# A change to a kernel

A Trainium2 kernel in raw Bass. Each change is traced through the code before it is run; then its result is given, and at the end why.

## The inputs

The reference program's inputs, by name, type and shape:

~~~text
x: float32 [16, 64, 256]
ctx_2048: float32 [16, 64, 256]
mask_BxS2_ik0: int32 [16, 64]
mask_Bx1xSxS2_ff0: float32 [16, 1, 64, 64]
L0_xattn_Wn: float32 [64, 64]
L0_xattn_bn: float32 [64]
L0_xattn_Wm: float32 [64, 64]
L0_xattn_bm: float32 [64]
L0_xattn_Wl: float32 [64, 64]
L0_xattn_bl: float32 [64]
L0_xattn_Wo: float32 [64, 64]
L0_xattn_bo: float32 [64]
L1_xattn_w_q: float32 [256, 256]
L1_xattn_w_k: float32 [256, 256]
L1_xattn_w_v: float32 [256, 256]
L1_xattn_w_o: float32 [256, 256]
L1_xattn_alpha: float32 []
L2_xattn_q_w: float32 [256, 256]
L2_xattn_q_b: float32 [256]
L2_xattn_kv_w: float32 [256, 512]
L2_xattn_kv_b: float32 [512]
L2_xattn_out_w: float32 [256, 256]
L2_xattn_out_b: float32 [256]
L2_xattn_postnorm_w: float32 [256]
L2_xattn_mlp_w1: float32 [256, 1024]
L2_xattn_mlp_b1: float32 [1024]
L2_xattn_mlp_w2: float32 [1024, 256]
L2_xattn_mlp_b2: float32 [256]
L3_xattn_Wq: float32 [256, 256]
L3_xattn_bq: float32 [256]
L3_xattn_Wk: float32 [256, 64]
L3_xattn_bk: float32 [64]
L3_xattn_Wv: float32 [256, 64]
L3_xattn_bv: float32 [64]
L3_xattn_Wo: float32 [256, 256]
L3_xattn_bo: float32 [256]
L3_xattn_gamma: float32 [256]
L3_xattn_beta: float32 [256]
~~~

## The kernel

This version passes the check below. Parts that the changes do not touch are left out, as marked.

~~~python
from contextlib import ExitStack
import concourse.bass as bass
from concourse import mybir
F32 = mybir.dt.float32
I32 = mybir.dt.int32
ALU = mybir.AluOpType
ACT = mybir.ActivationFunctionType
AX = mybir.AxisListType
P = 128
B, S, H = 16, 64, 256
KT = H // P
SLOTS = 2
TILES = B * S // P
TRIPS = TILES // SLOTS
BT = P // S
L2_HEADS, L2_D = 16, 16
# ... lines 17 to 19 left out
KVH, GROUPS, L3_D = 8, 4, 8
# ... lines 21 to 26 left out
ROWS = {"l1_alpha": 1, "l2_vb": H, "l2_ob": H, "mlp_b2": H, "l3_bv": KVH * L3_D, "l3_bo": H, "l3_gamma": H, "l3_beta": H}
# ... lines 28 to 30 left out
def each_trip(engine, body):
    body(0)
    with engine.Fori(1, TRIPS - 1) as i:
        body(i)
    body(TRIPS - 1)
def is_first(i):
    return isinstance(i, int) and i == 0
def is_last(i):
    return isinstance(i, int) and i == TRIPS - 1
def reached(i, k):
    return UNITS // UT * i + (k // UT + 1)
def spread(ap, axis, n):
    shape = list(ap.shape)
    return ap.unsqueeze(axis).broadcast_to(shape[:axis] + [n] + shape[axis:])
def build(nc, a, out, dump=None):
    ctx = ExitStack()
    with ctx:
        phase_memory = [ctx.enter_context(ExitStack())]
        phase_sems = []
        def sb(name, shape, dt=F32):
            return ctx.enter_context(nc.sbuf_tensor(name, shape, dt))
        def tb(name, shape):
            return phase_memory[0].enter_context(nc.sbuf_tensor(name, shape, F32))
# ... lines 54 to 59 left out
        def sem(name):
            phase_sems.append(nc.alloc_semaphore(name=name))
            return phase_sems[-1]
        def sems(name, n):
            return [sem(f"{name}{k}") for k in range(n)]
        bank = [ctx.enter_context(nc.psum_tensor(f"bank{k}", [P, 512], F32)) for k in range(8)]
        ident = sb("ident", [P, P])
        columns = sb("columns", [P, sum(COLUMNS.values())])
        rows_in = sb("rows_in", [P, sum(ROWS.values())])
# ... lines 69 to 71 left out
        kvh_mask = column("kvh_mask")
        rsqrt_power = sb("rsqrt_power", [P, 2])
        l0_eps = sb("l0_eps", [P, 2])
        l2_eps = sb("l2_eps", [P, 1])
        l3_eps = sb("l3_eps", [P, 1])
        scratch = sb("scratch", [P, 1])
        l0_wn = sb("l0_wn", [P, P])
        l0_wm = sb("l0_wm", [P, P])
        l0_first = sb("l0_first", [P, P + S + S + 1 + 2])
# ... lines 81 to 84 left out
        l0_wol = sb("l0_wol", [P, P])
        l0_bias = sb("l0_bias", [P, S])
        l1_weights = sb("l1_weights", [P, 4, KT, H])
        l1_wk, l1_wq, l1_wv, l1_woT = (l1_weights[:, n, :, :] for n in range(4))
        l1_kq = sb("l1_kq", [P, KT, H])
        l1_vo = sb("l1_vo", [P, KT, H])
        l1_alpha = row("l1_alpha")
        squares = sb("squares", [P, 6, KT, H])
# ... lines 93 to 97 left out
        mlp_w1 = sb("mlp_w1", [P, KT, FF])
        mlp_w2 = sb("mlp_w2", [P, FT, H])
        l3_kvw = sb("l3_kvw", [P, KT, P + S])
        l3_wk, l3_wv = l3_kvw[:, :, 0:P], l3_kvw[:, :, P:P + S]
        key_flags = sb("key_flags", [P, B, S], I32)
        key_bias = sb("key_bias", [P, B, L2_KEYS])
        ff_mask = sb("ff_mask", [P, B, S])
        qz = sb("qz", [P, SLOTS, KT, BT, 2, S])
        sc = sb("sc", [P, UT, QUARTERS, P])
        pT = sb("pT", [P, UT, QUARTERS, P])
        nmax = sb("nmax", [P, UT, KVH])
        rsum = sb("rsum", [P, SLOTS, H])
        attT = sb("attT", [P, SLOTS, H])
        ones2 = sb("ones2", [P, 2, 2, L2_D])
        ones3 = sb("ones3", [P, 2, 2, 2 * L3_D])
        res = sb("res", [P, SLOTS, H])
        hT = sb("hT", [P, TILES, KT, BT, 2, S])
        k3T = sb("k3T", [P, TILES, BT, S])
        v3 = sb("v3", [P, B, QUARTERS // 2, 4, 2 * L3_D])
        x2tok = sb("x2tok", [P, TILES, H])
        x3tok = sb("x3tok", [P, TILES, H])
        yT = sb("yT", [P, KT, TILES * P])
# ... lines 120 to 123 left out
        middle_loads = [
# ... lines 125 to 135 left out
        middle_in = nc.alloc_semaphore(name="middle_in")
        late_in = nc.alloc_semaphore(name="late_in")
        early_in = sem("early_in")
        blocks_in = sem("blocks_in")
        blocks_zeroed = sem("blocks_zeroed")
        zeroed = sem("zeroed")
        w_made = sem("w_made")
        w_kept = sem("w_kept")
        ones_made = sem("ones_made")
        powers_made = sem("powers_made")
        tail_zeroed = sem("tail_zeroed")
# ... lines 147 to 154 left out
        mn = tb("mn", [P, SLOTS, BT, H])
        mm = tb("mm", [P, SLOTS, H])
        vp0 = tb("vp0", [P, SLOTS, KT, BT, S])
        p0 = tb("p0", [P, UNITS0, KT, H])
# ... lines 159 to 164 stand in the diff
        with_eps = sems("with_eps_l0_", SLOTS)
        moments_made, rstd_made = sems("moments_made", SLOTS), sems("rstd_made", SLOTS)
        normed_made = sems("normed_made", SLOTS)
        xT_made, cT_made = sems("xT_made", SLOTS), sems("cT_made", SLOTS)
        xT_kept, cT_kept = sems("xT_kept", SLOTS), sems("cT_kept", SLOTS)
        vp_made, vp_kept = sems("vp_made", SLOTS), sems("vp_kept", SLOTS)
        m_made, m_kept = sems("m_made", SLOTS), sems("m_kept", SLOTS)
# ... lines 172 to 177 left out
        b_l1 = ((bank[1], bank[2]), (bank[3], bank[0]))
        l1_made, l1_kept = sem("l1_made"), sem("l1_kept")
        with nc.Block() as block:
            @block.sync
            def _(sp):
                for dst, src in loads:
                    sp.dma_start(dst, src).then_inc(early_in, 16)
                def trip(i):
                    for u in range(SLOTS):
                        n = SLOTS * i + u
                        if not is_first(i):
                            sp.wait_ge(normed_made[u], 2 * i)
                        if not is_first(i):
                            sp.wait_ge(xT_made[u], i)
                        if not is_first(i):
                            sp.wait_ge(cT_made[u], i)
                        if not is_first(i):
                            sp.wait_ge(vp_made[u], i)
                        sp.dma_start(x_ring[:, u, :], a["x"][n, :, :]).then_inc(x_in[u], 16)
                        sp.dma_start(c_ring[:, u, :], a["ctx"][n, :, :]).then_inc(c_in[u], 16)
                    if is_first(i):
                        sp.wait_ge(blocks_zeroed, 2)
                        for w, name in ((l0_wn, "l0_wnT"), (l0_wm, "l0_wmT")):
                            for b in range(BT):
                                sp.dma_start(w[b * S:(b + 1) * S, b * S:(b + 1) * S], a[name]).then_inc(blocks_in, 16)
                        for dst, src in middle_loads:
                            sp.dma_start(dst, src).then_inc(middle_in, 16)
                    if is_last(i):
                        for dst, src in late_loads:
                            sp.dma_start(dst, src).then_inc(late_in, 16)
                each_trip(sp, trip)
            @block.gpsimd
            def _(pool):
                nc.gpsimd.memset(l0_wn[:, :], 0.0).then_inc(blocks_zeroed, 1)
                nc.gpsimd.memset(l0_wm[:, :], 0.0).then_inc(blocks_zeroed, 1)
                nc.gpsimd.memset(rsqrt_power[:, :], -0.5).then_inc(powers_made, 1)
                nc.gpsimd.memset(l0_eps[:, :], L0_EPS).then_inc(powers_made, 1)
                nc.gpsimd.memset(l2_eps[:, :], H * RMS_EPS).then_inc(powers_made, 1)
                nc.gpsimd.memset(l3_eps[:, :], LN_EPS).then_inc(powers_made, 1)
                nc.gpsimd.memset(mn[:, :, :, :], 0.0).then_inc(zero0, 1)
                pool.wait_ge(powers_made, 4)
                def trip(i):
                    for u in range(SLOTS):
                        pool.wait_ge(moments_made[u], i + 1)
                        nc.gpsimd.tensor_tensor(rstd[:, u, :], moments[:, u, :, 1], l0_eps[:, :], ALU.add).then_inc(with_eps[u], 1)
                        pool.wait_ge(with_eps[u], i + 1)
                        nc.gpsimd.tensor_tensor(rstd[:, u, :], rstd[:, u, :], rsqrt_power[:, :], ALU.pow).then_inc(rstd_made[u], 1)
                each_trip(pool, trip)
                nc.gpsimd.memset(key_bias[:, :, :], 0.0).then_inc(tail_zeroed, 1)
                nc.gpsimd.memset(v3[:, :, :, :, :], 0.0).then_inc(tail_zeroed, 1)
            @block.tensor
            def _(pe):
                pe.wait_ge(early_in, 16 * len(loads))
                nc.tensor.matmul(bank[0][:, 0:S], l0_wl2, l0_woT, start=True, stop=True).then_inc(w_made, 1)
# ... lines 232 to 238 stand in the diff
                    pe.wait_ge(x_in[u], 16 * (i + 1))
                    if u or not is_first(i):
                        pe.wait_ge(xT_kept[v], before)
# ... lines 242 to 245 left out
                    if u or not is_first(i):
                        pe.wait_ge(cT_kept[v], before)
# ... lines 248 to 250 left out
                    if u or not is_first(i):
                        pe.wait_ge(vp_kept[v], before)
# ... lines 253 to 256 left out
                def project(i, u):
# ... lines 258 to 260 left out
                    if u or not is_first(i):
                        pe.wait_ge(m_kept[v], before)
# ... lines 263 to 265 left out
                def scores(i, k):
                    u, b = k // BT, k % BT
                    pe.wait_ge(m_kept[u], i + 1)
                    if k >= 2 or not is_first(i):
                        pe.wait_ge(p0_made[(k - 2) % UNITS0], i + 1 if k >= 2 else i)
                    for t in range(KT):
                        last = nc.tensor.matmul(b_s0[k % 2][:, t * H:(t + 1) * H], mn[:, u, b, t * P:(t + 1) * P],
# ... lines 273 to 283 left out
                def values(i, k):
                    u, b = k // BT, k % BT
                    pe.wait_ge(p0T_kept[k], i + 1)
                    pe.wait_ge(vp_kept[u], i + 1)
                    if k >= 1 or not is_first(i):
                        pe.wait_ge(o0_kept[(k - 1) % UNITS0], i + 1 if k >= 1 else i)
                    for t in range(KT):
                        for s in range(KT):
# ... lines 292 to 297 stand in the diff
                        scores(i, k + 2)
                    elif after:
                        scores(i + 1, k + 2 - UNITS0)
                    if after and k % BT == 1:
# ... lines 302 to 305 left out
                        turn(i + 1, 0)
                    if k == 0:
                        prepare(i, 1)
# ... lines 309 to 317 stand in the diff
                        scores(i, 1)
                        turn(i, 0)
# ... lines 320 to 339 stand in the diff
                    act.wait_ge(cT_made[u], i + 1)
                    nc.scalar.copy(hT[:, n, :, :, 0, :], b_cT[:, 0:H].rearrange("p (k b s) -> p k b s", k=KT, b=BT))\
                        .then_inc(cT_kept[u], 1)
# ... lines 343 to 345 left out
                    nc.scalar.copy(vp0[:, u, :, :, :], b_vp[:, 0:H].rearrange("p (k b s) -> p k b s", k=KT, b=BT))\
                        .then_inc(vp_kept[u], 1)
                def keep_projected(i, u):
# ... lines 349 to 351 left out
                    for b in range(BT):
                        rows = slice(b * S, (b + 1) * S)
                        nc.scalar.activation(mn[rows, u, b, :], b_m[rows, 0:H], ACT.Identity, bias=l0_bn[rows, 0:1])
                    nc.scalar.activation(mm[:, u, :], b_m[:, H:2 * H], ACT.Identity, bias=l0_bm[:, 0:1])\
                        .then_inc(m_kept[u], 1)
                def exps(i, k):
# ... lines 358 to 362 left out
                    for t in range(KT):
                        last = nc.scalar.activation(p0[:, k, t, :], b_s0[k % 2][:, t * H:(t + 1) * H], ACT.Exp,
                                                    bias=nmax0[:, k, t:t + 1], accum_out=sum0[:, k, t:t + 1])
                    last.then_inc(p0_made[k], 1)
                def slot(i, k):
                    after = not is_last(i)
# ... lines 369 to 388 left out
                act.wait_ge(l1_made, 1)
                for m in range(KT):
                    nc.scalar.mul(l1_kq[:, m, :], b_l1[0][m][:, H:2 * H], 1.0 / 16).then_inc(l1_kept, 1)
                act.wait_ge(l1_made, 2)
                for m in range(KT):
                    nc.scalar.copy(l1_vo[:, m, :], b_l1[1][m][:, H:2 * H]).then_inc(l1_kept, 1)
            @block.vector
            def _(dve):
# ... lines 397 to 421 left out
                def normalise(i, u):
# ... lines 423 to 425 left out
                    for j, ring in enumerate((x_ring, c_ring)):
                        nc.vector.tensor_scalar(normed[:, u, j, :], ring[:, u, :], moments[:, u, j, 0:1],
                                                rstd[:, u, j:j + 1], ALU.subtract, ALU.mult).then_inc(normed_made[u], 1)
                def keep_x(i, u):
# ... lines 430 to 432 left out
                    nc.vector.tensor_tensor(xT0[:, u, :, :, :].rearrange("p k b s -> p (k b) s"),
                                            b_xT[:, 0:H].rearrange("p (n s) -> p n s", s=S),
                                            spread(l0_bias[:, :], 1, KT * BT), ALU.add).then_inc(xT_kept[u], 1)
# ... lines 436 to 444 left out
                def finish(i, k):
# ... lines 446 to 450 left out
                    for t in range(KT):
                        last = nc.vector.scalar_tensor_tensor(
                            out=hT[:, SLOTS * i + u, t, b, 1, :], in0=b_o0[:, t * S:(t + 1) * S],
                            scalar=rsum0[:, k, t:t + 1], in1=xT0[:, u, t, b, :], op0=ALU.mult, op1=ALU.add)
                    last.then_inc(o0_kept[k], 1)
                def slot(i, k):
                    after = not is_last(i)
# ... lines 458 to 496 left out
        zero1 = sem("zero1")
        biases_scaled, key_bias_made = sem("biases_scaled"), sem("key_bias_made")
# ... lines 499 to 505 left out
        d1_made, x2_kept = sems("d1_made", SLOTS), sems("x2_kept", SLOTS)
# ... lines 507 to 509 left out
        with nc.Block() as block:
            @block.sync
            def _(sp):
                def trip(i):
                    for u in range(SLOTS):
                        if not is_first(i):
                            sp.wait_ge(v3_made[u], i)
                        sp.dma_start(c_ring1[:, u, :, :, :], hT[:, SLOTS * i + u, :, :, 0, :]).then_inc(c1_in[u], 16)
                        if not is_first(i):
                            sp.wait_ge(s1_made[u], i)
                        sp.dma_start(x_ring1[:, u, :, :, :], hT[:, SLOTS * i + u, :, :, 1, :]).then_inc(x1_in[u], 16)
                each_trip(sp, trip)
            @block.gpsimd
            def _(pool):
                nc.gpsimd.memset(p1[:, :, :], 0.0).then_inc(zero1, 1)
            @block.tensor
            def _(pe):
                def project(i, u):
                    v = 1 - u
                    before = i + 1 if u else i
                    pe.wait_ge(c1_in[u], 16 * (i + 1))
                    if u or not is_first(i):
# ... lines 532 to 572 left out
                def values(i, u):
                    pe.wait_ge(p1T_kept[u], i + 1)
                    pe.wait_ge(vp1_kept[u], i + 1)
                    if u or not is_first(i):
                        pe.wait_ge(x2_kept[1 - u], i + 1 if u else i)
# ... lines 578 to 581 left out
                pe.wait_ge(middle_in, 16 * len(middle_loads))
                def trip(i):
# ... lines 584 to 592 left out
                    if not is_last(i):
# ... lines 594 to 596 left out
                    if not is_last(i):
# ... lines 598 to 600 left out
            @block.scalar
            def _(act):
# ... lines 603 to 612 left out
                def keep_l3(i, u):
                    act.wait_ge(k3_made[u], i + 1)
                    nc.scalar.activation(k3T[:, SLOTS * i + u, :, :], b_k3[:, 0:P].rearrange("p (b s) -> p b s", b=BT),
                                         ACT.Identity, bias=l3_bk[:, 0:1]).then_inc(k3_kept[u], 1)
                def exps(i, u):
# ... lines 618 to 620 left out
                    for b in range(BT):
                        rows = slice(b * S, (b + 1) * S)
                        last = nc.scalar.activation(p1[rows, u, rows], b_s1[u][rows, rows], ACT.Exp,
# ... lines 624 to 630 left out
                act.wait_ge(middle_in, 16 * len(middle_loads))
                nc.scalar.mul(l2_qb, l2_qb, 1.0 / L2_D).then_inc(biases_scaled, 1)
                nc.scalar.mul(l3_bq, l3_bq, L3_D ** -0.5).then_inc(biases_scaled, 1)
                def trip(i):
# ... lines 635 to 642 left out
                    if not is_last(i):
# ... lines 644 to 646 left out
                    if not is_last(i):
                        exps(i + 1, 0)
                each_trip(act, trip)
            @block.vector
            def _(dve):
# ... lines 652 to 657 left out
                def scale(i, u):
# ... lines 659 to 661 left out
                    nc.vector.tensor_scalar(p1[:, u, :], p1[:, u, :], rsum1[:, u:u + 1], l1_alpha[:, 0:1],
                                            ALU.mult, ALU.mult).then_inc(p1_scaled[u], 1)
# ... lines 664 to 673 left out
                def finish(i, u):
                    dve.wait_ge(d1_made[u], i + 1)
                    nc.vector.tensor_tensor(hT[:, SLOTS * i + u, :, :, 1, :],
                                            b_d1[:, 0:H].rearrange("p (k b s) -> p k b s", k=KT, b=BT),
                                            hT[:, SLOTS * i + u, :, :, 1, :], ALU.add).then_inc(x2_kept[u], 1)
                dve.wait_ge(middle_in, 16 * len(middle_loads))
                def trip(i):
# ... lines 681 to 688 left out
                    if not is_last(i):
# ... lines 690 to 692 left out
                    if not is_last(i):
                        scale(i + 1, 0)
                each_trip(dve, trip)
                dve.wait_ge(late_in, 16 * len(late_loads))
                nc.vector.tensor_scalar(key_bias[:, :, 0:S], key_flags[:, :, :], 0, MASKED,
                                        ALU.is_equal, ALU.mult).then_inc(key_bias_made, 1)
        next_phase()
        ring = tb("ring", [P, SLOTS, KT, BT, 2, S])
        x_flat = tb("x_flat", [P, SLOTS, KT, BT, S])
        kz = tb("kz", [P, SLOTS, KT, QUARTERS, BT * L2_KEYS])
        keys2 = tb("keys2", [P, SLOTS, KT, BT * L2_KEYS])
        v2 = tb("v2", [P, SLOTS, BT, L2_HEADS // 2, 4, L2_D])
        sq = tb("sq", [P, SLOTS, H])
        ssq = tb("ssq", [P, SLOTS])
        rms = tb("rms", [P, SLOTS])
        zero2 = sem("zero2")
        ring2_in = sems("ring2_in", SLOTS)
        k2_made, q2_made, v2_made = sems("k2_made", SLOTS), sems("q2_made", SLOTS), sems("v2_made", SLOTS)
        k2_kept, q2_kept, v2_kept = sems("k2_kept", SLOTS), sems("q2_kept", SLOTS), sems("v2_kept", SLOTS)
        s2_made, s2_kept = sems("s2_made", UT), sems("s2_kept", UT)
        p2_made, p2T_made, p2T_kept = sems("p2_made", UT), sems("p2T_made", UT), sems("p2T_kept", UT)
        o2_made, att_made = sems("o2_made", SLOTS), sems("att_made", SLOTS)
        x2tok_made, x2tok_kept = sems("x2tok_made", SLOTS), sems("x2tok_kept", SLOTS)
# ... lines 716 to 723 left out
        b_s2 = (bank[3], bank[4])
        b_o2 = (bank[6], bank[2])
        with nc.Block() as block:
            @block.sync
            def _(sp):
                def trip(i):
                    for u in range(SLOTS):
                        if not is_first(i):
                            sp.wait_ge(x2tok_made[u], i)
                        sp.dma_start(ring[:, u, :, :, :, :], hT[:, SLOTS * i + u, :, :, :, :]).then_inc(ring2_in[u], 16)
                        sp.dma_start(x_flat[:, u, :, :, :], hT[:, SLOTS * i + u, :, :, 1, :]).then_inc(ring2_in[u], 16)
                each_trip(sp, trip)
            @block.gpsimd
            def _(pool):
                nc.gpsimd.memset(qz[:, :, :, :, :, :], 0.0).then_inc(zero2, 1)
                nc.gpsimd.memset(v2[:, :, :, :, :, :], 0.0).then_inc(zero2, 1)
                def mask_keys(i, u, m):
                    if m == 0:
                        pool.wait_ge(k2_kept[u], i + 1)
                        if not is_first(i):
                            pool.wait_ge(s2_made[UT - 1], reached(i, UT * (u + 1) - 1 - UNITS))
                    nc.gpsimd.tensor_tensor(kz[:, u, m, :, :], spread(keys2[:, u, m, :], 1, QUARTERS),
                                            spread(quarter_mask[:, :], 2, H), ALU.mult).then_inc(kz_made[u], 1)
                def rms_of(i, u):
                    pool.wait_ge(ssq_made[u], i + 1)
                    nc.gpsimd.tensor_tensor(rms[:, u:u + 1], ssq[:, u:u + 1], l2_eps[:, :], ALU.add).then_inc(with_eps[u], 1)
                    pool.wait_ge(with_eps[u], i + 1)
                    nc.gpsimd.tensor_tensor(rms[:, u:u + 1], rms[:, u:u + 1], rsqrt_power[:, 0:1], ALU.pow)\
                        .then_inc(rms_made[u], 1)
                def trip(i):
                    if is_first(i):
                        for u in range(SLOTS):
                            for m in range(KT):
                                mask_keys(i, u, m)
                    if not is_last(i):
                        mask_keys(i + 1, 0, 0)
                    if not is_first(i):
                        rms_of(i - 1, 1)
                    if not is_last(i):
                        mask_keys(i + 1, 0, 1)
                        mask_keys(i + 1, 1, 0)
                    rms_of(i, 0)
                    if not is_last(i):
                        mask_keys(i + 1, 1, 1)
                each_trip(pool, trip)
                rms_of(TRIPS - 1, 1)
            @block.tensor
            def _(pe):
                def project_keys(i, u):
                    pe.wait_ge(ring2_in[u], 32 * (i + 1))
                    if u or not is_first(i):
                        pe.wait_ge(v2_kept[1 - u], i + u)
                    for m in range(KT):
                        for k in range(KT):
                            last = nc.tensor.matmul(b_kv2[:, m * H:(m + 1) * H], l2_kw[:, k, m * P:(m + 1) * P],
                                                    ring[:, u, k, :, :, :], start=(k == 0), stop=(k == KT - 1))
                    last.then_inc(k2_made[u], 1)
                def project_queries(i, u):
                    if u or not is_first(i):
                        pe.wait_ge(x2tok_kept[1 - u], i + u)
                    for m in range(KT):
                        for k in range(KT):
                            last = nc.tensor.matmul(b_qx2[:, m * P:(m + 1) * P], l2_qw[:, k, m * P:(m + 1) * P],
                                                    ring[:, u, k, :, 1, :], start=(k == 0), stop=(k == KT - 1))
                    last.then_inc(q2_made[u], 1)
                def project_values(i, u):
                    pe.wait_ge(k2_kept[u], i + 1)
                    for b in range(BT):
                        for k in range(KT):
                            last = nc.tensor.matmul(b_kv2[:, b * H:(b + 1) * H], ring[:, u, k, b, :, :], l2_vw[:, k, :],
                                                    start=(k == 0), stop=(k == KT - 1))
                    last.then_inc(v2_made[u], 1)
                def stream(i, u):
                    pe.wait_ge(q2_kept[u], i + 1)
                    for k in range(KT):
                        last = nc.tensor.transpose(b_qx2[:, k * P:(k + 1) * P], x_flat[:, u, k, :, :], ident[:, :])
                    last.then_inc(x2tok_made[u], 1)
                def scores(i, k):
# ... lines 802 to 806 left out
                    nc.tensor.matmul(b_s2[k % 2][:, :], qz[:, u, m, b, :, :], kz[:, u, m, :, b * L2_KEYS:(b + 1) * L2_KEYS],
# ... lines 808 to 815 left out
                def values(i, k):
# ... lines 817 to 822 left out
                    for w, col in ((v2[:, u, b, :, :, :], 0), (None, H)):
# ... lines 824 to 905 left out
            def _(act):
                act.wait_ge(zero2, 2)
# ... lines 908 to 926 left out
                def keep_stream(i, u):
                    act.wait_ge(x2tok_made[u], i + 1)
# ... lines 929 to 999 left out
            def _(dve):
                dve.wait_ge(zero2, 2)
                def keep_values(i, u):
# ... lines 1003 to 1005 left out
                    for b in range(BT):
                        last = nc.vector.tensor_tensor(v2[:, u, b, :, 0:4:3, :],
                                                       b_kv2[:, b * H:(b + 1) * H].rearrange("p (h o d) -> p h o d", o=2, d=L2_D),
                                                       l2_vb[:, :].rearrange("p (h o d) -> p h o d", o=2, d=L2_D), ALU.add)
                    last.then_inc(v2_kept[u], 1)
                def maxima(i, k):
# ... lines 1012 to 1015 left out
                    nc.vector.tensor_tensor(sc[:, k % UT, :, :], b_s2[k % 2][:, :].rearrange("p (h n) -> p h n", h=QUARTERS),
                                            spread(key_bias[:, BT * (SLOTS * i + u) + b, :], 1, QUARTERS),
# ... lines 1018 to 1021 left out
                def normalise(i, u):
# ... lines 1023 to 1027 left out
                    nc.vector.tensor_tensor(attT[:, u, :], b_o2[u][:, 0:H], rsum[:, u, :], ALU.mult).then_inc(att_made[u], 1)
# ... lines 1029 to 1036 left out
                def rms_norm(i, u):
                    dve.wait_ge(rms_made[u], i + 1)
                    nc.vector.tensor_scalar(res[:, u, :], res[:, u, :], rms[:, u:u + 1], float(H) ** 0.5,
                                            ALU.mult, ALU.mult).then_inc(y_made[u], 1)
                def slot(i, k):
                    after = not is_last(i)
# ... lines 1043 to 1071 left out
                rms_norm(TRIPS - 1, 0)
                normalise(TRIPS - 1, 1)
                residual(TRIPS - 1, 1)
                rms_norm(TRIPS - 1, 1)
# ... lines 1076 to 1079 left out
        up_made, gelu_made = sems("up_made", UPS), sems("gelu_made", UPS)
        down_made, x3_kept = sems("down_made", SLOTS), sems("x3_kept", SLOTS)
        x2b_made = sem("x2b_made")
        chain3 = sem("chain3")
        b_down = (bank[4], bank[5])
        with nc.Block() as block:
            @block.gpsimd
            def _(pool):
                with pool.Fori(0, TILES) as n:
                    nc.gpsimd.tensor_tensor(x2tok[:, n, :], x2tok[:, n, :], mlp_b2[:, :], ALU.add).then_inc(x2b_made, 1)
            @block.tensor
            def _(pe):
                def trip(i):
                    for j in range(UPS):
                        if not is_first(i):
                            pe.wait_ge(gelu_made[j], i)
                        for f in range(2):
                            for k in range(KT):
                                last = nc.tensor.matmul(bank[j][:, f * TOK:(f + 1) * TOK],
                                                        mlp_w1[:, k, (2 * j + f) * P:(2 * j + f + 1) * P],
                                                        yT[:, k, bass.ds(i * TOK, TOK)], start=(k == 0), stop=(k == KT - 1))
                        last.then_inc(up_made[j], 1)
                    for u in range(SLOTS):
                        if not is_first(i):
                            pe.wait_ge(x3_kept[u], i)
                        for f in range(FT):
                            if u == 0 and f % 2 == 0:
                                pe.wait_ge(gelu_made[f // 2], i + 1)
                            last = nc.tensor.matmul(b_down[u][:, 0:H], gT[:, f, u * P:(u + 1) * P], mlp_w2[:, f, :],
                                                    start=(f == 0), stop=(f == FT - 1))
                        last.then_inc(down_made[u], 1)
                each_trip(pe, trip)
            @block.scalar
            def _(act):
                def trip(i):
                    for j in range(UPS):
                        act.wait_ge(up_made[j], i + 1)
                        if not is_first(i):
                            act.wait_ge(down_made[1], i)
                        for f in range(2):
                            last = nc.scalar.activation(gT[:, 2 * j + f, :], bank[j][:, f * TOK:(f + 1) * TOK],
                                                        ACT.Gelu_apprx_tanh, bias=mlp_b1[:, 2 * j + f:2 * j + f + 1])
                        last.then_inc(gelu_made[j], 1)
                each_trip(act, trip)
            @block.vector
            def _(dve):
                def trip(i):
                    for u in range(SLOTS):
                        dve.wait_ge(down_made[u], i + 1)
                        dve.wait_ge(x2b_made, SLOTS * i + u + 1)
                        nc.vector.tensor_tensor(x3tok[:, SLOTS * i + u, :], b_down[u][:, 0:H], x2tok[:, SLOTS * i + u, :],
                                                ALU.add).then_inc(x3_kept[u], 1)
                each_trip(dve, trip)
        next_phase()
        x3_ring = tb("x3_ring", [P, SLOTS, H])
        x3T = tb("x3T", [P, SLOTS, KT, P])
        k3z = tb("k3z", [P, SLOTS, BT, KVH, S])
        v3z = tb("v3z", [P, SLOTS, BT, QUARTERS // 2, 4, 2 * L3_D])
        stats3 = tb("stats3", [P, SLOTS, 6])
        moments3 = tb("moments3", [P, SLOTS, 2])
        rstd3 = tb("rstd3", [P, SLOTS])
        result = tb("result", [P, SLOTS, H])
        x3_in = sems("x3_in", SLOTS)
        k3z_made, v3z_made = sems("k3z_made", SLOTS), sems("v3z_made", SLOTS)
        x3T_made, x3T_kept = sems("x3T_made", SLOTS), sems("x3T_kept", SLOTS)
        q3_made, q3_kept = sems("q3_made", SLOTS), sems("q3_kept", SLOTS)
        s3_made, s3_kept, s3_less_max = sems("s3_made", UT), sems("s3_kept", UT), sems("s3_less_max", UT)
        p3_made, p3T_made, p3T_kept = sems("p3_made", UT), sems("p3T_made", UT), sems("p3T_kept", UT)
        o3_made, att3_made = sems("o3_made", SLOTS), sems("att3_made", SLOTS)
        wo3_made, wo3_kept = sems("wo3_made", SLOTS), sems("wo3_kept", SLOTS)
# ... lines 1150 to 1157 left out
        with nc.Block() as block:
            @block.sync
            def _(sp):
                def load(i, u):
                    if not is_first(i):
                        sp.wait_ge(x3T_made[u], i)
                    sp.dma_start(x3_ring[:, u, :], x3tok[:, SLOTS * i + u, :]).then_inc(x3_in[u], 16)
                def store(i, u):
                    sp.wait_ge(result_made[u], i + 1)
                    sp.dma_start(out[SLOTS * i + u, :, :], result[:, u, :]).then_inc(stored[u], 16)
                def trip(i):
                    if is_first(i):
                        load(i, 0)
                        load(i, 1)
                    if not is_last(i):
                        load(i + 1, 0)
                        load(i + 1, 1)
                    if not is_first(i):
                        store(i - 1, 0)
                        store(i - 1, 1)
                each_trip(sp, trip)
                store(TRIPS - 1, 0)
                store(TRIPS - 1, 1)
                for u in range(SLOTS):
                    sp.wait_ge(stored[u], 16 * TRIPS)
            @block.gpsimd
            def _(pool):
                def keys(i, u):
                    if not is_first(i):
                        pool.wait_ge(s3_made[UT - 1], reached(i, UT * (u + 1) - 1 - UNITS))
                    for b in range(BT):
                        last = nc.gpsimd.tensor_tensor(k3z[:, u, b, :, :], spread(k3T[:, SLOTS * i + u, b, :], 1, KVH),
                                                       spread(kvh_mask[:, :], 2, S), ALU.mult)
                    last.then_inc(k3z_made[u], 1)
                def values(i, u):
                    if not is_first(i):
                        pool.wait_ge(o3_made[u], i)
                    nc.gpsimd.tensor_copy(v3z[:, u, :, :, :, :].rearrange("p b j e f -> p (b j e f)"),
                                          v3[:, bass.ds(BT * (SLOTS * i + u), BT), :, :, :].rearrange("p b j g e -> p (b j g e)"))\
                        .then_inc(v3z_made[u], 1)
# ... lines 1198 to 1203 left out
                def less_max(i, k):
                    pool.wait_ge(nmax3_made[k % UT], reached(i, k))
                    s = sc[:, k % UT, :, :].rearrange("p h (g n) -> p (h g) n", g=2)
                    nc.gpsimd.tensor_tensor(s, s, spread(nmax[:, k % UT, :], 2, S), ALU.add).then_inc(s3_less_max[k % UT], 1)
                def slot(i, k):
                    after = not is_last(i)
# ... lines 1210 to 1215 left out
                    if after and k == 1:
                        keys(i + 1, 0)
# ... lines 1218 to 1221 left out
                    if after and k == 5:
                        keys(i + 1, 1)
                    if k == 7:
                        deviation(i, 0)
                def trip(i):
                    if is_first(i):
                        keys(i, 0)
                        less_max(i, 0)
                        values(i, 0)
                        less_max(i, 1)
                        less_max(i, 2)
                        keys(i, 1)
                        values(i, 1)
                    for k in range(UNITS):
                        slot(i, k)
                each_trip(pool, trip)
                deviation(TRIPS - 1, 1)
            @block.tensor
            def _(pe):
                def turn_stream(i, u):
                    pe.wait_ge(x3_in[u], 16 * (i + 1))
                    if u or not is_first(i):
                        pe.wait_ge(x3T_kept[1 - u], i + u)
                    for k in range(KT):
                        last = nc.tensor.transpose(b_x3T[:, k * P:(k + 1) * P], x3_ring[:, u, k * P:(k + 1) * P], ident[:, :])
# ... lines 1247 to 1256 left out
                def scores(i, k):
                    u, b, m = k // UT, k // KT % BT, k % KT
                    pe.wait_ge(q3_kept[u], i + 1)
                    pe.wait_ge(k3z_made[u], i + 1)
                    if k >= 2 or not is_first(i):
                        pe.wait_ge(s3_kept[(k - 2) % UT], reached(i, k - 2))
                    nc.tensor.matmul(b_s3[k % 2][:, :], qz[:, u, m, b, :, :], k3z[:, u, b, :, :], start=True, stop=True)\
# ... lines 1264 to 1271 left out
                def values(i, k):
                    u, b, m = k // UT, k // KT % BT, k % KT
                    pe.wait_ge(p3T_kept[k % UT], reached(i, k))
                    if k % UT == 0:
                        pe.wait_ge(v3z_made[u], i + 1)
# ... lines 1277 to 1297 left out
                def slot(i, k):
                    after = not is_last(i)
# ... lines 1300 to 1335 left out
            def _(act):
# ... lines 1337 to 1352 left out
                def exps(i, k):
                    act.wait_ge(s3_less_max[k % UT], reached(i, k))
                    nc.scalar.activation(sc[:, k % UT, :, :], sc[:, k % UT, :, :], ACT.Exp).then_inc(p3_made[k % UT], 1)
# ... lines 1356 to 1391 left out
            def _(dve):
# ... lines 1393 to 1403 left out
                def normalise(i, u):
# ... lines 1405 to 1409 left out
                    nc.vector.tensor_tensor(attT[:, u, :], b_o3[u][:, 0:H], rsum[:, u, :], ALU.mult).then_inc(att3_made[u], 1)
                def finish(i, u):
                    dve.wait_ge(wo3_made[u], i + 1)
                    nc.vector.tensor_tensor(res[:, u, :], b_end3[:, 0:H], x3tok[:, SLOTS * i + u, :], ALU.add).then_inc(wo3_kept[u], 1)
# ... lines 1414 to 1420 left out
                def deliver(i, u):
                    dve.wait_ge(rstd3_made[u], i + 1)
                    nc.vector.tensor_scalar(res[:, u, :], res[:, u, :], moments3[:, u, 0:1], rstd3[:, u:u + 1],
                                            ALU.subtract, ALU.mult).then_inc(centred[u], 1)
                    dve.wait_ge(centred[u], i + 1)
                    nc.vector.tensor_tensor(res[:, u, :], res[:, u, :], l3_gamma[:, :], ALU.mult).then_inc(scaled[u], 1)
# ... lines 1427 to 1460 left out
        if dump is not None:
            name, ap = dump
            taken = {"hT": hT, "k3T": k3T, "v3": v3, "x2tok": x2tok, "x3tok": x3tok, "yT": yT, "key_bias": key_bias}[name]
            dumped = sem("dumped")
            with nc.Block() as block:
                @block.sync
                def _(sp):
                    sp.dma_start(ap, taken[tuple([slice(None)] * len(taken.shape))]).then_inc(dumped, 16)
                    sp.wait_ge(dumped, 16)
# ... lines 1470 to 1519 left out
~~~

## The check

Each version is built for the chip and then run in the instruction-level simulator with its race detector on. The run must end, and the outputs must be finite and agree with the reference within bounds. A version can fail by a data race, a semaphore race, a deadlock, NaN or inf, wrong values, a read of memory that it has not written, or a refusal by the build. The simulator fills memory that was never written with NaN and refuses most reads of bytes that still belong to an earlier tile.

## Change 1, to the kernel above

~~~diff
--- before.py
+++ after.py
@@ -159,6 +159,7 @@
         p0T = tb("p0T", [P, UNITS0, KT, H])
         nmax0 = tb("nmax0", [P, UNITS0, KT])
         sum0 = tb("sum0", [P, UNITS0, KT])
+        warm = tb("warm", [P, 1])
         rsum0 = tb("rsum0", [P, UNITS0, KT])
         x_in, c_in = sems("x_in", SLOTS), sems("c_in", SLOTS)
         zero0 = sem("zero0")
@@ -232,7 +233,6 @@
                 nc.tensor.matmul(bank[1][:, 0:S], l0_bl.broadcast_to([S, P]), l0_woT,
                                  start=True, stop=True).then_inc(w_made, 1)
                 pe.wait_ge(w_kept, BT + 1)
-                pe.wait_ge(blocks_in, 16 * 2 * BT)
                 def prepare(i, u):
                     v = 1 - u
                     before = i + 1 if u else i
@@ -292,6 +292,18 @@
                             last = nc.tensor.matmul(b_o0[:, t * S:(t + 1) * S], p0T[:, k, s, t * P:(t + 1) * P],
                                                     vp0[:, u, s, b, :], start=(s == 0), stop=(s == KT - 1))
                     last.then_inc(o0_made[k], 1)
+                def products_for_l1():
+                    pe.wait_ge(middle_in, 16 * len(middle_loads))
+                    pe.wait_ge(xT_kept[SLOTS - 1], TRIPS)
+                    pe.wait_ge(cT_kept[SLOTS - 1], TRIPS)
+                    pe.wait_ge(vp_kept[SLOTS - 1], TRIPS)
+                    pe.wait_ge(m_kept[SLOTS - 1], TRIPS)
+                    for (w, v), banks in zip(((l1_wk, l1_wq), (l1_wv, l1_woT)), b_l1):
+                        for m in range(KT):
+                            for k in range(KT):
+                                last = nc.tensor.matmul(banks[m][:, H:2 * H], w[:, k, m * P:(m + 1) * P],
+                                                        v[:, k, :], start=(k == 0), stop=(k == KT - 1))
+                        last.then_inc(l1_made, 1)
                 def slot(i, k):
                     after = not is_last(i)
                     if k + 2 < UNITS0:
@@ -309,9 +321,12 @@
                     if after and k == BT:
                         prepare(i + 1, 0)
                     values(i, k)
+                    if is_last(i) and k == BT:
+                        products_for_l1()
                 def trip(i):
                     if is_first(i):
                         prepare(i, 0)
+                        pe.wait_ge(blocks_in, 16 * 2 * BT)
                         project(i, 0)
                         project(i, 1)
                         scores(i, 0)
@@ -320,20 +335,10 @@
                     for k in range(UNITS0):
                         slot(i, k)
                 each_trip(pe, trip)
-                pe.wait_ge(middle_in, 16 * len(middle_loads))
-                pe.wait_ge(xT_kept[SLOTS - 1], TRIPS)
-                pe.wait_ge(cT_kept[SLOTS - 1], TRIPS)
-                pe.wait_ge(vp_kept[SLOTS - 1], TRIPS)
-                pe.wait_ge(m_kept[SLOTS - 1], TRIPS)
-                for (w, v), banks in zip(((l1_wk, l1_wq), (l1_wv, l1_woT)), b_l1):
-                    for m in range(KT):
-                        for k in range(KT):
-                            last = nc.tensor.matmul(banks[m][:, H:2 * H], w[:, k, m * P:(m + 1) * P],
-                                                    v[:, k, :], start=(k == 0), stop=(k == KT - 1))
-                    last.then_inc(l1_made, 1)
             @block.scalar
             def _(act):
                 act.wait_ge(zero0, 1)
+                nc.scalar.activation(warm[:, :], mn[:, 0, 0, 0:1], ACT.Exp)
                 act.wait_ge(early_in, 16 * len(loads))
                 def prepare(i, u):
                     n = SLOTS * i + u
~~~

### Trace

1. The hunks in order.
 - Line 162: new phase tensor `warm`, [P, 1] F32, 4 bytes per partition.
 - Line 235: `pe.wait_ge(blocks_in, 16 * 2 * BT)` leaves the PE prologue.
 - After `values`: new function `products_for_l1`, with four `*_kept[1]` waits, `middle_in`, eight matmuls into columns H:2H of banks 1, 2, 3, 0, and two increments of `l1_made`.
 - In the PE `slot`: call of it when `is_last(i) and k == BT`.
 - In the PE `trip`: the `blocks_in` wait now follows `prepare(i, 0)`.
 - After `each_trip(pe, trip)`: the same products are removed.
 - Scalar prologue: an Exp from `mn[:, 0, 0, 0:1]` into `warm`.

2. Numbers. P=128, S=64, H=256, so KT=2, BT=2, TILES=8, SLOTS=2, TRIPS=4. Since `u, b = k // BT, k % BT`, four units per trip serve two slots; UNITS0 is 4. `each_trip` calls body(0), a loop over 1 and 2 with a non-int index, then body(3). `is_last` is true only for the int 3, so the new call is emitted once, in trip 3 slot 2.

3. The moved `blocks_in` wait. Who reads `l0_wn` and `l0_wm`? The sync queue fills four 64x64 blocks, each adding 16, giving 64 = 16 * 2 * BT, so the threshold still means all landed. In trip 0 the PE runs `prepare(0, 0)`, then the wait, then `project(0, 0)`. Does `prepare` read the two block matrices? Its matmul operands are left out. The printed parts show its products being xT, cT and vp: it waits `x_in[u]`, `xT_kept`, `cT_kept`, `vp_kept`. `project` is the one gated by `m_kept`, and its result is what the scalar engine turns into `mn` and `mm` with `l0_bn` and `l0_bm`, the matching names of `l0_wn` and `l0_wm`. The matrices are block diagonal over [b, s], and `b_m[rows, 0:H]` has those rows on partitions. The printed names place the reads in `project`, after the wait. Every later `prepare` and `project` follows it in the PE stream.

4. Did the old wait protect anything else by implication? The DMAs into `x_ring` and `c_ring` are issued before the blocks; `x_in[u]` is awaited on its own line. The constants have `early_in`, and `w_kept` is still awaited at BT + 1 before `prepare`. Nothing printed leaned on the removed wait.

5. Could moving it hang the start? The sync engine needs `blocks_zeroed` at 2, from two unconditional Pool memsets, and its trip 0 has no wait on the PE. The wait closes.

6. The moved products, deadlock first. In trip 3 slot 2 the PE has run `values(3, 2)`, then waits `middle_in`, `xT_kept[1]`, `cT_kept[1]`, `vp_kept[1]`, `m_kept[1]`, the last four at 4.
 - `middle_in`: issued by sync in trip 0 and needing nothing from trip 3.
 - `vp_kept[1]` at 4: `values(3, 2)` has u = 1 and already waits `vp_kept[u], i + 1`, which is 4.
 - `cT_kept[1]` at 4: the scalar code copies cT and increments `cT_kept[u]` before the `vp0` copy in the same function, on a strict FIFO engine. It follows from the previous item.
 - `m_kept[1]` at 4: `scores(3, 2)` waits `m_kept[u], i + 1` with u = 1. It runs in slot 0 of trip 3 through `scores(i, k + 2)`, so it is met.
 - `xT_kept[1]` at 4: needs `prepare(3, 1)` on the PE, which slot 0 runs by `if k == 0: prepare(i, 1)`, and `keep_x(3, 1)` on the vector engine.

7. Can `keep_x(3, 1)` sit behind something the PE issues only after the products? The vector `slot` is left out. `finish(3, 2)` reads `xT0[:, 1, t, b, :]`, which `keep_x(3, 1)` writes on the same engine, so a correct order places `keep_x(3, 1)` before `finish(3, 2)`. What remains on the PE after the products is slot 3: no scores, as k + 2 is 5 and `after` is false, and `values(3, 3)`; possibly a turn, whose placement is left out. The result of `values(3, 3)` is consumed by `finish(3, 3)`, after `finish(3, 2)`. No cycle appears.

8. Bank conflicts. Which banks are 0 to 3 in this phase? The table of `b_xT`, `b_cT`, `b_vp`, `b_m`, `b_s0`, `b_o0` is left out. The evidence: the old block waited on exactly xT, cT, vp and m being kept, and wrote four banks. `b_m` spans 0:2H, a full 2 KiB bank; each `b_s0` also spans 2H, a full bank, and there are two; the turned p0 needs at least one; `b_o0` one. With xT, cT and vp that is eight.

9. Could `b_o0` be among banks 0 to 3? In the old place nothing awaited `o0_kept[3]`, so the vector `finish(3, 3)` would have read that bank during the products; a PSUM collision is raised per bank and quadrant whatever the columns. The passing order therefore excludes `b_o0`. For the score banks and the turned-p0 bank the old place was shielded: `values(3, 3)` waits `p0T_kept[3]`. In the new place `p0T_kept[3]` may be pending while the products run, so sharing with the turned-p0 bank would now matter. Against it stands the four-for-four match of waits to banks. If all four names are separate banks, the remaining four are scores, turned p0 and output, none in 0 to 3.

10. Are the four banks quiet from then on? Their last fillings are `prepare(3, 1)` and the projection of slot 1 for trip 3, already kept by the waits in step 6. Slot 3 has `after` false, so no prepare or project for a next trip. Each start=True clears bits of a bank that holds no open group; the data of H:2H stays until the scalar copies read `b_l1[0][m][:, H:2 * H]`.

11. `l1_made`. It reaches 1 and 2, both from the PE in order. The scalar engine waits for 1 and 2 after its trips, so an early increment only satisfies it sooner. The count is unchanged, and the old block is gone, so no third or fourth increment follows.

12. The operands: `l1_wk` and the rest are SBUF slices [P, 128] and [P, 256], output 256 fp32 columns. `products_for_l1` binds its own `v` and `last` and is defined before `slot`. `middle_in` is awaited first.

13. The warm Exp. It reads `mn[:, 0, 0, 0:1]`. Is it written? Pool's `nc.gpsimd.memset(mn...)` increments `zero0`, and `act.wait_ge(zero0, 1)` stands just before, so all 128 rows are 0.0. Exp(0) is 1 with no bias; the third-layer `exps` uses the same form without bias. Legal operands: SBUF to SBUF, 4-byte.

14. Does it race with later writes to `mn`? Only the scalar engine's `keep_projected` writes it, later in a queue that the Trainium skill's PSUM page calls strict FIFO, and after a PE product. An earlier read before a later write is the safe direction. `warm` is never read, so the missing increment leaves no consumer. Its bytes are reused in a later phase only after later incrementing scalar instructions and the end of the block.

15. Space: 4 bytes plus padding, later names shifted by that; fp32 alignment holds. No total can be formed.

16. Weighing. Nothing printed breaks. The riskiest new access is the products' write into banks 0 to 3 while unit 3 is still in flight; `pe.wait_ge(m_kept[SLOTS - 1], TRIPS)` and its three siblings close it, resting on the bank table that is left out. The forecast is a pass.

Verdict before the run: it passes the check (chance of passing: 86 in 100).

### Result

The version failed with a data race.

~~~text
RaceCondition: Single-core race (core 0)
WRITE(mn) without proper synchronization with prior op READ(mn) which is Activation instruction #1, but this WRITE is only synchronized with Activation instructions through #0.
Prior Instruction I-487 : ACT Activation wait:S[zero0]>=1 out=[dt.float32@warm_set:[[1, 128], [1, 1]]] in=[dt.float32@mn_set:[[1024, 128], [1, 1]], 0, 1, 0] func=ActivationFunctionType.Exp 
Current Instruction I-494 : ACT Activation wait:S[m_made0]>=1 out=[dt.float32@mn_set:[[1024, 64], [1, 256]]] in=[dt.float32@bank0_set:[[512, 64], [1, 256]], dt.float32@l0_first_set+257:[[259, 64], [1, 1]], 1, 0] func=ActivationFunctionType.Identity 
~~~

## Why change 1 failed

Another version passed the same check. Against the failing version (the hunks that bear on the fault; 8 others are left out):

~~~diff
--- before.py
+++ after.py
@@ -338,7 +347,8 @@
             @block.scalar
             def _(act):
                 act.wait_ge(zero0, 1)
-                nc.scalar.activation(warm[:, :], mn[:, 0, 0, 0:1], ACT.Exp)
+                act.wait_ge(powers_made, 4)
+                nc.scalar.activation(warm[:, :], l2_eps[:, :], ACT.Exp)
                 act.wait_ge(early_in, 16 * len(loads))
                 def prepare(i, u):
                     n = SLOTS * i + u
~~~

The added `nc.scalar.activation(warm[:, :], mn[:, 0, 0, 0:1], ACT.Exp)` reads `mn` and carries no `then_inc`. It is I-487, Activation instruction #1. I-494 is the first `nc.scalar.activation(mn[rows, u, b, :], ...)` in `keep_projected`: 64 rows, 256 columns, from bank0. Both cover column 0 of rows 0 to 63.

I-494 waits only `S[m_made0]>=1`, which orders it after Activation instructions "through #0". No increment awaited before I-494 carries the completion of #1. The deciding rule behind the message: a write after a read on the scalar engine needs a wait or an explicit drain between them, and queue order does not count.

The write of `mn` also stands in the original passing kernel. There the printed code has no Activation read of `mn`, and the Pool memset was ordered by `zero0`.

The repair, `act.wait_ge(powers_made, 4)` and `l2_eps[:, :]` as input, cures it. The four Pool memsets each add 1, so `l2_eps` is written before the read, and no printed line writes it later.

Only the checker objects. The code settles this: the read alters nothing in `mn`, and its only product, `warm`, has no reader, so even a late read could not reach an output. Not run on a chip.

The trace in hindsight. Step 14 went wrong. It found the exact pair, then closed it with "an earlier read before a later write is the safe direction" and "strict FIFO". The PSUM page's strict FIFO describes the ScalarE queue; the step took it for the completion order that the race check asks for. The Trainium skill's VectorE page already warns that a same-engine read after a write, a ScalarE accumulator output included, can be stale without a semaphore. It does not state the write-after-read case, so nothing cited closed it.

The missing `then_inc` was visible. The step took that as harmless because `warm` has no consumer, although a later writer of the input has to be ordered after the read too. "After a PE product" does not help: no printed line makes the PE wait on the warm Exp before that product. Step 14's claim about the reuse of `warm`'s bytes was likewise not shown.

Step 16 carried the error on: "Nothing printed breaks" was false, and it took the products' write for the riskiest new access.

The message reports nothing against steps 3 to 11, but it names one race only. The other version passes the simulator, but eight of its hunks are left out, so the printed diff does not show whether it keeps the moved wait and products.

To carry over. When a warm-up instruction without an increment is added, look for every later write of its input, on the same engine too, and require a semaphore path or an explicit drain between the read and that write, or read a constant that nothing rewrites.
